# Double-buffering the split attention context in the closing slots, with the output projection, context splits and transposes reordered across PE, Act and Pool

A Trainium2 kernel in raw Bass, reviewed for correctness before it was run.

## The reference

~~~python
import numpy as np
import jax
import jax.numpy as jnp
def _softmax(x, axis=-1):
    return jax.nn.softmax(x, axis=axis)
def _gelu(x):
    return jax.nn.gelu(x, approximate=True)
def _silu(x):
    return jax.nn.silu(x)
def _sigmoid(x):
    return jax.nn.sigmoid(x)
def _layernorm(x, axis=-1, eps=1e-05):
    m = jnp.mean(x, axis=axis, keepdims=True)
    v = jnp.var(x, axis=axis, keepdims=True)
    return (x - m) / jnp.sqrt(v + eps)
def _scatter_add(tgt, idx, src, axis=0):
    return tgt.at[idx].add(src)
def _segment_sum(src, seg, n):
    return jax.ops.segment_sum(src, seg, n)
kernel_name = 'mk_sandwich_d1_jaxref_r4_5beb32'
def setup_inputs(seed: int=0):
    np.random.seed(seed)
    _w = jnp.asarray
    def _L0_attn_setup():
        import jax, jax.numpy as jnp
        import numpy as np
        B, S, D = (2, 512, 256)
        H, P = (16, 64)
        NUM_OUT = 256
        key = jax.random.key(seed)
        ks = jax.random.split(key, 9)
        sc = 0.05
        return {'x': jax.random.normal(ks[0], (B, S, D), jnp.float32), 'q_w': jax.random.normal(ks[1], (H, P, D), jnp.float32) * sc, 'q_b': jax.random.normal(ks[2], (H, 1, P), jnp.float32) * sc, 'k_w': jax.random.normal(ks[3], (H, P, D), jnp.float32) * sc, 'k_b': jax.random.normal(ks[4], (H, 1, P), jnp.float32) * sc, 'v_w': jax.random.normal(ks[5], (H, P, D), jnp.float32) * sc, 'v_b': jax.random.normal(ks[6], (H, 1, P), jnp.float32) * sc, 'l_w': jax.random.normal(ks[7], (NUM_OUT, P * H), jnp.float32) * sc, 'l_b': jax.random.normal(ks[8], (1, NUM_OUT), jnp.float32) * sc}
    _L0_attn_in = _L0_attn_setup()
    def _L0_ffn_setup():
        import jax, jax.numpy as jnp
        import numpy as np
        DIM = 256
        def _reference_tuple_inner(x, W_r, W_k, W_v, mu_r, mu_k):
            B, T, C = x.shape
            x_prev = jnp.concatenate([jnp.zeros((B, 1, C), x.dtype), x[:, :-1, :]], axis=1)
            xr = mu_r * x + (1.0 - mu_r) * x_prev
            xk = mu_k * x + (1.0 - mu_k) * x_prev
            r = jax.nn.sigmoid(jnp.einsum('btc,dc->btd', xr, W_r))
            k = jnp.einsum('btc,dc->btd', xk, W_k)
            k_act = jnp.square(jax.nn.relu(k))
            out = r * jnp.einsum('btc,dc->btd', k_act, W_v)
            new_state = x[:, -1, :]
            return (out, new_state)
        key = jax.random.key(seed)
        ks = jax.random.split(key, 6)
        B, T, C = (8, 512, DIM)
        x = jax.random.normal(ks[0], (B, T, C), dtype=jnp.float32)
        s = 1.0 / np.sqrt(C)
        W_r = jax.random.uniform(ks[1], (C, C), jnp.float32, -s, s)
        W_k = jax.random.uniform(ks[2], (C, C), jnp.float32, -s, s)
        W_v = jax.random.uniform(ks[3], (C, C), jnp.float32, -s, s)
        mu_r = jax.random.uniform(ks[4], (C,), jnp.float32)
        mu_k = jax.random.uniform(ks[5], (C,), jnp.float32)
        return {'x': x, 'W_r': W_r, 'W_k': W_k, 'W_v': W_v, 'mu_r': mu_r, 'mu_k': mu_k}
    _L0_ffn_in = _L0_ffn_setup()
    _d = {'L0_attn_x': _L0_attn_in['x'], 'L0_attn_q_w': _L0_attn_in['q_w'], 'L0_attn_q_b': _L0_attn_in['q_b'], 'L0_attn_k_w': _L0_attn_in['k_w'], 'L0_attn_k_b': _L0_attn_in['k_b'], 'L0_attn_v_w': _L0_attn_in['v_w'], 'L0_attn_v_b': _L0_attn_in['v_b'], 'L0_attn_l_w': _L0_attn_in['l_w'], 'L0_attn_l_b': _L0_attn_in['l_b'], 'L0_ffn_W_r': _L0_ffn_in['W_r'], 'L0_ffn_W_k': _L0_ffn_in['W_k'], 'L0_ffn_W_v': _L0_ffn_in['W_v'], 'L0_ffn_mu_r': _L0_ffn_in['mu_r'], 'L0_ffn_mu_k': _L0_ffn_in['mu_k']}
    _x0 = _d['L0_attn_x']
    _d['L0_attn_x'] = jax.random.normal(jax.random.fold_in(jax.random.key(seed), 1), (8, 1024, 256), dtype=_x0.dtype)
    del _x0
    return _d
def reference(L0_attn_x, L0_attn_q_w, L0_attn_q_b, L0_attn_k_w, L0_attn_k_b, L0_attn_v_w, L0_attn_v_b, L0_attn_l_w, L0_attn_l_b, L0_ffn_W_r, L0_ffn_W_k, L0_ffn_W_v, L0_ffn_mu_r, L0_ffn_mu_k):
    def _L0_attn_ref(x, q_w, q_b, k_w, k_b, v_w, v_b, l_w, l_b):
        import jax, jax.numpy as jnp
        import numpy as np
        B, S, D = (2, 512, 256)
        H, P = (16, 64)
        NUM_OUT = 256
        q = jnp.einsum('bsd,hpd->bhsp', x, q_w) + q_b
        k = jnp.einsum('bsd,hpd->bhsp', x, k_w) + k_b
        v = jnp.einsum('bsd,hpd->bhsp', x, v_w) + v_b
        scores = jnp.einsum('bhqp,bhkp->bhqk', q, k) / jnp.sqrt(jnp.float32(P))
        attn = jax.nn.softmax(scores, axis=2)
        ctx = jnp.einsum('bhqk,bhkp->bqhp', attn, v)
        concat = ctx.reshape(ctx.shape[0], ctx.shape[1], H * P)
        out = concat @ l_w.T + l_b
        return out
    def _L0_ffn_ref(x, W_r, W_k, W_v, mu_r, mu_k):
        import jax, jax.numpy as jnp
        import numpy as np
        DIM = 256
        def _reference_tuple_inner(x, W_r, W_k, W_v, mu_r, mu_k):
            B, T, C = x.shape
            x_prev = jnp.concatenate([jnp.zeros((B, 1, C), x.dtype), x[:, :-1, :]], axis=1)
            xr = mu_r * x + (1.0 - mu_r) * x_prev
            xk = mu_k * x + (1.0 - mu_k) * x_prev
            r = jax.nn.sigmoid(jnp.einsum('btc,dc->btd', xr, W_r))
            k = jnp.einsum('btc,dc->btd', xk, W_k)
            k_act = jnp.square(jax.nn.relu(k))
            out = r * jnp.einsum('btc,dc->btd', k_act, W_v)
            new_state = x[:, -1, :]
            return (out, new_state)
        return _reference_tuple_inner(x, W_r, W_k, W_v, mu_r, mu_k)[0]
    x = L0_attn_x
    x = x + _layernorm(_L0_attn_ref(_layernorm(x, axis=-1), L0_attn_q_w, L0_attn_q_b, L0_attn_k_w, L0_attn_k_b, L0_attn_v_w, L0_attn_v_b, L0_attn_l_w, L0_attn_l_b), axis=-1)
    x = x + _layernorm(_L0_ffn_ref(_layernorm(x, axis=-1), L0_ffn_W_r, L0_ffn_W_k, L0_ffn_W_v, L0_ffn_mu_r, L0_ffn_mu_k), axis=-1)
    return x
_drawn_inputs = setup_inputs
def setup_inputs(seed=0):
    import zlib
    import numpy as np
    out = dict(_drawn_inputs(seed))
    spreads = {}
    factors = {}
    for name, (base, spread) in spreads.items():
        noise = np.random.default_rng([zlib.crc32(name.encode()), seed]).standard_normal(out[name].shape)
        drawn = base * np.exp(spread * noise) if base else spread * noise
        out[name] = jnp.asarray(drawn.astype(out[name].dtype))
    for name, factor in factors.items():
        out[name] = (out[name] * factor).astype(out[name].dtype)
    return out
~~~

## The kernel before

This version passed the check below.

Parts that the change does not touch are left out, as marked.

~~~python
from contextlib import ExitStack
import concourse.bass as bass
from concourse import mybir
F32 = mybir.dt.float32
F32R = mybir.dt.float32r
ALU = mybir.AluOpType
ACT = mybir.ActivationFunctionType
AX = mybir.AxisListType
P = 128
HALF = 512
EPS = 1e-5
def attention_ffn_block(nc, x, wqk, bqk, wv, vb, wl, lb, ffn, mu, out, v_scr, c_scr):
    tokens, D = x.shape
    PAIRS = wqk.shape[0] - 1
    HP = PAIRS * P
    Dh = P // 2
    S = 1024
    B = tokens // S
    KT = S // P
    DC = D // P
    SLOTS = B * PAIRS
    assert PAIRS == 8 and KT == 8 and DC == 2 and S == 2 * HALF and B >= 3
# ... lines 23 to 26 left out
    with ExitStack() as ctx:
        def sb(name, shape, dt=F32):
            return ctx.enter_context(nc.sbuf_tensor(name, shape, dt))
        def sem(name):
            return ctx.enter_context(nc.semaphore(name))
# ... lines 32 to 75 left out
        score = [ctx.enter_context(nc.psum_tensor(f"score{h}", [P, S], F32)) for h in range(2)]
        context = ctx.enter_context(nc.psum_tensor("context", [P, S], F32))
        side = [ctx.enter_context(nc.psum_tensor(f"side{j}", [P, HALF], F32)) for j in range(2)]
# ... lines 79 to 95 left out
        v_scaled_done, lo_first, lo_done, w_lo_done, c_lo_done, ka_lo_done, mix_lo_done = sems(
            "v_scaled_done lo_first lo_done w_lo_done c_lo_done ka_lo_done mix_lo_done")
        rstd_in, rstd_att, rstd_x1, rstd_ff = sems("rstd_in rstd_att rstd_x1 rstd_ff")
        x_in_dma, w_raw_dma, x_res_dma, c_in_dma, v_pair_dma, v_out_dma, q_dma = sems(
# ... lines 100 to 102 left out
        IN = "stats mean norm high low v0 v1".split()
        POST = "bias stats mean norm x1 x1_stats x1_mean y".split()
        MIX = "diff mix high".split()
        TAIL = "square high gate product stats mean norm out".split()
        FF = "relu exp sum".split()
        AHEAD = {
            "pe": ((context_done, 2), (xn_transposed, 1), (v_done, 2), (qk_done, 4), (att_done, 1),
                   (y_transposed, 1), (ffr_done, 1), (ffv_done, 1)),
            "dve": ((in_step, len(IN)), (post_step, len(POST)), (mix_step, len(MIX)), (tail_step, 2 * len(TAIL))),
            "act": ((exp_done, 2), (xt_done, 1), (c_out_done, 1)),
            "pool": ((v_scaled_done, 8), (lo_done, 2), (w_lo_done, 1), (c_lo_done, 1), (ka_lo_done, 1)),
            "sp": ((v_out_dma, 16), (q_dma, 32), (c_out_dma, 16), (out_dma, 16)),
        }
        sp_passed, pool_passed, act_passed, dve_passed = sems("sp_passed pool_passed act_passed dve_passed")
        def exp_at(i, kt, h):
            return i * 16 + (kt * 2 + h + 3)
        def context_at(i, kt):
            return i * 8 + (kt + 3)
        def in_at(i, step):
            return i * len(IN) + (IN.index(step) + 1 + len(IN))
        def post_at(n, step):
            return n * len(POST) + (POST.index(step) + 1 + len(POST))
        def mix_at(n, step):
            return n * len(MIX) + (MIX.index(step) + 1 + len(MIX))
        def tail_at(n, step):
            return n * len(TAIL) + (TAIL.index(step) + 1 + 2 * len(TAIL))
        def ff_at(n, step):
            return n * len(FF) + (FF.index(step) + 1)
        def y_at(n, step):
            return n * 2 + step
        QK = (("k", 0), ("q", 0), ("q", 1), ("k", 1))
        def f_at(n, u):
            return n * 4 + (u + 1)
        def hi_at(n, u):
            return n * 4 + (u + 1)
        def lo_at(n, u):
            return n * 4 + (u + 3)
        def qk_at(n, u):
            return n * 4 + (u + 5)
        def v_at(i, c):
            return i * 2 + (c + 3)
        class Slot:
            def __init__(self, i, b, p, par, qk=True, pre=True, post=True, tail=True, more=True):
                self.i, self.b, self.p, self.par, self.more = i, b, p, par, more
                self.qk, self.pre, self.post, self.tail = qk, pre, post, tail
        def walk(fori, first_tiles, slot, last_slot):
            first_tiles()
            with fori(0, 4) as q:
                for par in range(2):
                    slot(Slot(q * 2 + par, 0, q * 2 + par, par, post=False, tail=False))
            slot(Slot(8, 1, 0, 0, tail=False))
            slot(Slot(9, 1, 1, 1))
            with fori(0, 3) as q:
# ... lines 156 to 162 left out
            with fori(0, 3) as q:
                for par in range(2):
                    slot(Slot(q * 2 + (first + par), B - 1, q * 2 + par, par, pre=False))
            slot(Slot(first + 6, B - 1, 6, 0, pre=False))
            slot(Slot(first + 7, B - 1, 7, 1, pre=False, qk=False, more=False))
            last_slot(first, first - 1, None, 1)
            with fori(0, 3) as q:
                for par in range(2):
                    last_slot(q * 2 + (first + 1 + par), q * 2 + (first + par), q * 2 + (first - 1 + par), par)
            last_slot(first + 7, first + 6, first + 5, 0, more=False)
            last_slot(None, SLOTS - 1, SLOTS - 2, 1)
            last_slot(None, None, SLOTS - 1, 0)
        def halves(c):
            return slice(c * HALF, (c + 1) * HALF)
        def head_rows(h):
            return slice(h * Dh, (h + 1) * Dh)
        raw = e_ring[:, :, :].rearrange("p a c -> p (a c)")
        raw_wl = raw[:, 0:2 * S].rearrange("p (g d) -> p g d", d=D)
        raw_ffn = raw[:, 2 * S:2 * S + 3 * DC * D].rearrange("p (w c) -> p w c", w=3)
        raw_x = raw[:, 2 * S:4 * S].rearrange("p (t d) -> p t d", d=D)
        def first_tile(t):
            return raw_x[:, t, :]
        def first_bank(t, c):
            return (context, score[1])[t % 2][:, halves(c)]
        def first_transposed(t):
            bank = side[t - 6][:, :] if t >= 6 else (score[0], score[1], context)[t // 2][:, halves(t % 2)]
            return bank[:, 0:D]
        SIDE0, SIDE1, LAST_K, LAST_R, LAST_Y = range(5)
        banks = [side[0][:, :], side[1][:, :], context[:, 0:HALF], context[:, HALF:S], score[0][:, 0:HALF]]
        OUT_PARTS = ((0, 2), (2, 5), (5, 8))
        block = ctx.enter_context(nc.Block())
        @block.sync
        def _(sp):
            for s, n in AHEAD["sp"]:
                sp.sem_inc(s, n)
            for g in range(2):
                sp.dma_start(first_tile(slice(4 * g, 4 * g + 4)),
                             x_tiles[4 * g:4 * g + 4].rearrange("n p d -> p n d")).then_inc(first_x_dma[g], 16)
            sp.dma_start(e_ring[:, 0:2, :], wv).then_inc(wv_dma, 16)
            sp.dma_start(v_bias[:, :], vb.partition_broadcast(P)).then_inc(bias_dma, 16)
            sp.dma_start(qk_bias[:, :, :], bqk).then_inc(bias_dma, 16)
            sp.dma_start(l_bias[:, :], lb.partition_broadcast(P)).then_inc(bias_dma, 16)
            sp.dma_start(mu_sb[:, :, :], mu).then_inc(bias_dma, 16)
            def load_x(i):
                sp.wait_ge(xn_transposed, i + 1)
                sp.sem_inc(sp_passed, 1)
                sp.dma_start(x_n[:, :], x_tiles[i + 8]).then_inc(x_in_dma, 16)
            def load_w(n, pair):
                sp.wait_ge(w_lo_done, n + 1)
                sp.sem_inc(sp_passed, 1)
                sp.dma_start(w_raw[:, :, :], wqk[pair]).then_inc(w_raw_dma, 16)
# ... lines 214 to 235 left out
            def load_context(n, stored):
                sp.wait_ge(c_lo_done, n + 1)
                sp.sem_inc(sp_passed, 1)
                sp.wait_ge(c_out_dma, stored)
                sp.sem_inc(sp_passed, 1)
                sp.dma_start(c_in[:, :, :], c_scr_tiles[n]).then_inc(c_in_dma, 16)
            def load_residual(n, par):
                sp.wait_ge(tail_step, tail_at(n - 2, "out"))
# ... lines 244 to 263 left out
            def slot(s):
# ... lines 265 to 272 left out
                if s.pre:
                    store_v(s.i, s.b + 1, s.p)
                    sp.wait_ge(v_out_dma, s.i * 16 + 32)
                    sp.sem_inc(sp_passed, 1)
                if s.more:
                    load_v(s.i + 1, 1 - s.par)
                if s.qk:
                    move_k(s.i + 1, 1 - s.par, 0)
                    move_q(s.i + 1, 1 - s.par)
            def last_slot(n, a, o, par, more=True):
                if n is not None and o is None:
                    load_context(n, 16 * SLOTS + 16)
                if n is not None and more:
                    load_context(n + 1, 16 * SLOTS + 16)
                if n is not None:
# ... lines 288 to 293 left out
        def _(pool):
# ... lines 295 to 304 left out
            pool.wait_ge(pool_ready, 2)
            def low(out, full, high):
                return pool.tensor_tensor(out, full, high.bitcast(F32), ALU.subtract)
            def power(row, sem_, at, done, n):
                pool.wait_ge(sem_, at)
# ... lines 310 to 315 left out
            def split_w(n):
# ... lines 317 to 319 left out
                pool.sem_inc(pool_passed, 1)
                low(w_lo[:, :, :], w_raw[:, :, :], w_hi[:, :, :]).then_inc(w_lo_done, 1)
            def split_qk(n, par, u):
                pool.wait_ge(hi_done, hi_at(n, u))
# ... lines 324 to 327 left out
                    pool.sem_inc(pool_passed, 1)
                for h, done in enumerate((lo_first, lo_done)):
                    rows = head_rows(h)
                    if kind == "q":
                        low(q_lo[rows, halves(c)], qk_f[rows, u % 2, :],
                            q_st[rows, par, h, halves(c)]).then_inc(done, 1)
                    else:
                        low(k_sw[rows, par, h, halves(c)], qk_f[rows, u % 2, :],
                            k_st[rows, par, h, halves(c)]).then_inc(done, 1)
                    pool.wait_ge(done, n * 4 + (u + 1) if h == 0 else lo_at(n, u))
                    pool.sem_inc(pool_passed, 1)
            def scale_v(s, kt):
                pool.wait_ge(inv_done, s.i * 8 + (kt + 1))
                pool.sem_inc(pool_passed, 1)
                if kt == 0:
                    pool.wait_ge(v_pair_dma, s.i * 16 + 16)
                    pool.sem_inc(pool_passed, 1)
                pool.tensor_tensor(v_scaled[:, kt % 2, :].rearrange("p (h c) -> p h c", h=2),
                                   v_pair[:, s.par, kt, :].rearrange("p (h c) -> p h c", h=2),
                                   e_inv[:, kt % 2, :].unsqueeze(2).broadcast_to([P, 2, Dh]),
                                   ALU.mult).then_inc(v_scaled_done, 1)
            def split_context(n):
                pool.wait_ge(c_hi_done, n + 1)
                pool.sem_inc(pool_passed, 1)
                pool.wait_ge(att_done, n + 1)
                pool.sem_inc(pool_passed, 1)
                low(c_lo[:, :, :], c_in[:, :, :], c_hi[:, :, :]).then_inc(c_lo_done, 1)
            def split_ka(n):
                pool.wait_ge(tail_step, tail_at(n, "high"))
                pool.sem_inc(pool_passed, 1)
                low(ka_lo[:, :, :], k_sq[:, :, :], ka_hi[:, :, :]).then_inc(ka_lo_done, 1)
            def split_mix(n):
                pool.wait_ge(mix_step, mix_at(n, "high"))
                pool.sem_inc(pool_passed, 1)
                low(mix_lo[:, :, :, :], mix[:, :, :, :], mix_hi[:, :, :, :]).then_inc(mix_lo_done, 1)
            def first_tiles():
                for g in range(2):
                    tiles = slice(4 * g, 4 * g + 4)
                    pool.wait_ge(first_moments, 4 * g + 4)
                    pool.tensor_tensor(first_eps[:, tiles].unsqueeze(2), first_mean[:, tiles, 1:2],
                                       eps[:, :].unsqueeze(1).broadcast_to([P, 4, 1]),
                                       ALU.add).then_inc(first_power, 1)
                    pool.wait_ge(first_power, 2 * g + 1)
                    pool.tensor_tensor(first_rstd[:, tiles], first_eps[:, tiles], neg_half[:, :].broadcast_to([P, 4]),
                                       ALU.pow).then_inc(first_power, 1)
                split_w(0)
                for u in range(3):
                    split_qk(0, 0, u)
# ... lines 376 to 383 left out
            def slot(s):
                n, o = s.i - 8, s.i - 9
                for kt in range(KT):
# ... lines 387 to 395 left out
                    if kt == 2 and s.qk:
                        split_w(s.i + 1)
                    if kt == 2 and s.post:
                        split_context(n)
                    if kt == 3 and s.tail:
                        split_mix(o)
                    if kt == 5 and s.tail:
                        split_ka(o)
                    if 3 <= kt <= 5 and s.qk:
                        split_qk(s.i + 1, 1 - s.par, kt - 3)
                    if kt == 6 and s.tail:
                        power_ff(o)
            def last_slot(n, a, o, par, more=True):
                if n is not None and o is None:
                    split_context(n)
                if a is not None:
                    power_att(a)
                if o is not None:
                    split_ka(o)
                if a is not None:
                    power_x1(a)
                if o is not None:
                    power_ff(o)
                if a is not None:
                    split_mix(a)
                if n is not None and more:
                    split_context(n + 1)
            walk(pool.Fori, first_tiles, slot, last_slot)
        @block.scalar
        def _(act):
            for s, n in AHEAD["act"]:
                act.sem_inc(s, n)
            act.wait_ge(bias_dma, 64)
            act.activation(qk_bias[:, 0, :], qk_bias[:, 0, :], ACT.Copy, scale=Dh ** -0.5).then_inc(bias_ready, 1)
            act.wait_ge(bias_ready, 1)
            def high_w(n):
                act.wait_ge(w_raw_dma, n * 16 + 16)
                act.wait_ge(qk_done, qk_at(n - 1, 3))
                act.activation(w_hi[:, :, :], w_raw[:, :, :], ACT.Copy).then_inc(w_hi_done, 1)
            def keep_xt(i, buf, t):
                act.wait_ge(in_step, in_at(i, "low"))
                act.sem_inc(act_passed, 1)
                for dst, src in ((xt_hi, xn_hi), (xt_lo, xn_lo)):
                    last = act.activation(dst[:, buf, :, bass.ts(t, P)], src[:, :, :].bitcast(F32), ACT.Copy)
                last.then_inc(xt_done, 1)
            def full_qk(n, pair, u):
                act.wait_ge(qk_done, qk_at(n, u))
                act.wait_ge(lo_done, lo_at(n, u - 2))
                act.sem_inc(act_passed, 1)
                act.activation(qk_f[:, u % 2, :], side[1][:, :], ACT.Identity,
                               bias=qk_bias[:, "qk".index(QK[u][0]), bass.ds(pair, 1)],
                               scale=Dh ** -0.5 if QK[u][0] == "q" else 1.0).then_inc(f_done, 1)
            def high_qk(n, par, u):
                kind, c = QK[u]
                act.wait_ge(f_done, f_at(n, u))
                for h in range(2):
                    last = act.activation((q_st if kind == "q" else k_st)[head_rows(h), par, h, halves(c)],
                                          qk_f[head_rows(h), u % 2, :], ACT.Copy)
                last.then_inc(hi_done, 1)
            def exps(i, kt):
                for h in range(2):
# ... lines 457 to 466 left out
            def ff_gate(n, bank):
# ... lines 468 to 470 left out
                act.wait_ge(ff_step, ff_at(n, "exp"))
                act.activation(gate[:, :], gate[:, :], ACT.Copy, bias=1.0).then_inc(ff_step, 1)
            def keep_y(n, t, bank):
                act.wait_ge(mix_step, mix_at(n - 1, "mix"))
                act.sem_inc(act_passed, 1)
                act.activation(y_t[:, :, 0:1], y_t[:, :, P:P + 1], ACT.Copy,
                               scale=not_first[:, bass.ds(t, 1)]).then_inc(y_step, 1)
                act.wait_ge(y_transposed, n + 2)
                act.wait_ge(y_step, y_at(n, 1))
                act.activation(y_t[:, :, 1:P + 1], banks[bank][:, 0:D].rearrange("p (c t) -> p c t", c=DC),
                               ACT.Copy).then_inc(y_step, 1)
            def keep_context(i):
                act.wait_ge(context_done, context_at(i, 7))
                act.wait_ge(c_out_dma, i * 16 + 16)
                act.activation(c_out[:, :], context[:, :], ACT.Copy).then_inc(c_out_done, 1)
            def store_context(i, b, p):
                act.wait_ge(c_out_done, i + 2)
# ... lines 488 to 492 left out
            def first_tiles():
                high_w(0)
                for t in range(KT):
                    act.wait_ge(first_t, t + 1)
                    act.activation(xt_hi[:, 0, :, bass.ts(t, P)],
                                   first_transposed(t).rearrange("p (c t) -> p c t", c=DC),
                                   ACT.Copy).then_inc(first_high, 1)
                act.wait_ge(wv_dma, 16)
                act.activation(wv_hi[:, :, :], e_ring[:, 0:2, :], ACT.Copy).then_inc(wv_high, 1)
                for u in range(3):
                    full_qk(0, 0, u)
                    high_qk(0, 0, u)
                act.wait_ge(wl_dma, 16)
                act.activation(wl_hi[:, :, :], raw_wl, ACT.Copy).then_inc(weights_high, 1)
                act.wait_ge(ffn_dma, 16)
                act.activation(ffn_hi[:, :, :, :].rearrange("p w c d -> p w (c d)"), raw_ffn,
                               ACT.Copy).then_inc(weights_high, 1)
                act.wait_ge(weights_split, 1)
                for d in first_v_dma:
                    act.wait_ge(d, 16 * KT // 2)
                exps(0, 0)
            def slot(s):
                n, o = s.i - 8, s.i - 9
                for kt in range(KT):
# ... lines 517 to 519 left out
                    if kt == 2 and s.tail:
                        keep_y(o, s.p, SIDE0)
                    if kt == 4 and s.tail:
                        ff_relu(o, SIDE0)
                    if kt == 5 and s.tail:
                        ff_gate(o, SIDE0)
                    if 3 <= kt <= 5 and s.qk:
                        full_qk(s.i + 1, s.p + 1, kt - 3)
                        high_qk(s.i + 1, 1 - s.par, kt - 3)
                    if kt < KT - 1:
                        exps(s.i, kt + 1)
                    elif s.more:
                        exps(s.i + 1, 0)
                    if kt == 1 and s.pre:
                        keep_xt(s.i, (s.b + 1) % 2, s.p)
                    if kt == 1 and s.qk:
                        high_w(s.i + 1)
                keep_context(s.i)
                store_context(s.i, s.b, s.p)
                if s.tail:
                    store_out(o)
            def high_context(n):
                act.wait_ge(c_in_dma, n * 16 + 16)
                act.wait_ge(att_done, n + 1)
                act.activation(c_hi[:, :, :], c_in[:, :, :], ACT.Copy).then_inc(c_hi_done, 1)
            def last_slot(n, a, o, par, more=True):
                if n is not None and o is None:
                    high_context(n)
                if o is not None:
                    ff_relu(o, LAST_K)
                    ff_gate(o, LAST_R)
                if n is not None and more:
                    high_context(n + 1)
                if a is not None:
                    keep_y(a, a - (SLOTS - 9), LAST_Y)
                if o is not None:
                    store_out(o)
            walk(act.Fori, first_tiles, slot, last_slot)
        @block.vector
        def _(dve):
            for s, n in AHEAD["dve"]:
                dve.sem_inc(s, n)
            dve.memset(y_t[:, :, :], 0.0)
            def high(out, full):
                return dve.tensor_copy(out, full)
            def low(out, full, high_part):
                return dve.tensor_tensor(out, full, high_part.bitcast(F32), ALU.subtract)
            def moments(row, src, sem_, at_src, at_stats):
                if at_src is not None:
                    dve.wait_ge(sem_, at_src)
                dve.bn_stats(stats[:, row, :], src).then_inc(sem_, 1)
                dve.wait_ge(sem_, at_stats)
                dve.sem_inc(dve_passed, 1)
                dve.bn_aggr(mean_var[:, row, :], stats[:, row, :]).then_inc(sem_, 1)
            def normalise(out, src, row):
                return dve.tensor_scalar(out, src, mean_var[:, row, 0:1], rstd[:, row:row + 1],
                                         ALU.subtract, ALU.mult)
            def in_moments(i):
# ... lines 578 to 582 left out
            def in_split(i):
# ... lines 584 to 588 left out
                dve.wait_ge(in_step, in_at(i, "high"))
                low(xn_lo[:, :, :], xn, xn_hi[:, :, :]).then_inc(in_step, 1)
            def in_v(i, c):
                dve.wait_ge(v_done, v_at(i, c))
# ... lines 593 to 596 left out
            def maxima(i, kt):
                for h in range(2):
                    dve.wait_ge(scores_done, i * 16 + (kt * 2 + h + 1))
                    dve.reduce_max(neg_max[:, kt % 2, h:h + 1], score[h][:, :], AX.X,
                                   negate=True).then_inc(max_done, 1)
            def inverse(i, kt):
                dve.wait_ge(exp_done, exp_at(i, kt, 1))
                dve.reciprocal(e_inv[:, kt % 2, :], e_sum[:, kt % 2, :]).then_inc(inv_done, 1)
            def post_high_context(n):
                dve.wait_ge(c_in_dma, n * 16 + 16)
                dve.wait_ge(att_done, n + 1)
                high(c_hi[:, :, :], c_in[:, :, :]).then_inc(c_hi_done, 1)
            def post_attention(n):
                dve.wait_ge(att_done, n + 2)
                dve.wait_ge(y_transposed, n + 1)
                dve.tensor_tensor(att[:, :], side[0][:, 0:D], l_bias[:, :], ALU.add).then_inc(post_step, 1)
# ... lines 613 to 623 left out
            def post_mix(n):
# ... lines 625 to 629 left out
                for w in range(2):
                    for c in range(DC):
                        last = dve.scalar_tensor_tensor(mix[:, w, c, :], mix[:, 1, c, :], mu_sb[:, w, c:c + 1],
                                                        y_t[:, c, 0:P], ALU.mult, ALU.add)
                last.then_inc(mix_step, 1)
                dve.wait_ge(mix_step, mix_at(n, "mix"))
                high(mix_hi[:, :, :, :], mix[:, :, :, :]).then_inc(mix_step, 1)
# ... lines 637 to 656 left out
            def first_tiles():
# ... lines 658 to 670 left out
                for t in range(KT):
                    dve.wait_ge(first_high, t + 1)
                    low(xt_lo[:, 0, :, bass.ts(t, P)], first_transposed(t).rearrange("p (c t) -> p c t", c=DC),
                        xt_hi[:, 0, :, bass.ts(t, P)]).then_inc(first_low, 1)
                dve.wait_ge(wv_high, 1)
                low(wv_lo[:, :, :], e_ring[:, 0:2, :], wv_hi[:, :, :]).then_inc(wv_split, 1)
                dve.wait_ge(bias_dma, 64)
                for t in range(KT):
# ... lines 679 to 692 left out
            def slot(s):
                n, o = s.i - 8, s.i - 9
                for kt in range(KT):
# ... lines 696 to 712 left out
                    if kt < KT - 1:
                        maxima(s.i, kt + 1)
                    elif s.more:
                        maxima(s.i + 1, 0)
                    if kt == 0 and s.pre:
# ... lines 718 to 726 left out
                    if kt == 5 and s.tail:
                        tail_gate(o)
            def last_slot(n, a, o, par, more=True):
                if a is not None:
                    post_attention(a)
# ... lines 732 to 747 left out
        def _(pe):
# ... lines 749 to 751 left out
            def take(bank, *freed):
                for done, at in busy[bank]:
                    pe.wait_ge(done, at)
                busy[bank] = list(freed)
            def split_product(out, pairs, first=True, last=True):
                terms = [t for a_hi, a_lo, b_hi, b_lo in pairs
                         for t in ((a_hi, b_hi), (a_hi, b_lo), (a_lo, b_hi))]
                for k, (a, b) in enumerate(terms):
                    mm = pe.matmul(out, a, b, start=first and k == 0, stop=last and k == len(terms) - 1)
                return mm
            def transpose_xn(i):
                take(0, (in_step, in_at(i, "low")))
                pe.wait_ge(in_step, in_at(i, "norm"))
                for c in range(DC):
                    mm = pe.transpose(side[0][:, bass.ts(c, P)], x_n[:, bass.ts(c, P)], ident[:, :])
                mm.then_inc(xn_transposed, 1)
            def project_v(i, c):
                take(1 - c, (in_step, in_at(i, ("v0", "v1")[c])))
                pe.wait_ge(in_step, in_at(i, "low"))
                split_product(side[1 - c][:, :],
                              [(xn_hi[:, k, :], xn_lo[:, k, :], wv_hi[:, k, halves(c)], wv_lo[:, k, halves(c)])
                               for k in range(DC)]).then_inc(v_done, 1)
            def project_qk(n, u):
# ... lines 775 to 778 left out
                kind, half = QK[u]
                w = slice(0, P) if kind == "q" else slice(P, 2 * P)
                buf = (n // 8) % 2
                split_product(side[1][:, :],
                              [(w_hi[:, k, w], w_lo[:, k, w], xt_hi[:, buf, k, halves(half)],
                                xt_lo[:, buf, k, halves(half)]) for k in range(DC)]).then_inc(qk_done, 1)
            def scores(i, par, kt):
                if kt == 0:
                    pe.wait_ge(q_dma, i * 32 + 64)
                    pe.wait_ge(k_dma[0], i * 64 + 64)
                if kt == KT // 2:
                    pe.wait_ge(k_dma[1], i * 64 + 64)
                for h in range(2):
                    pe.wait_ge(exp_done, i * 16 + (kt * 2 + h + 1))
                    for c in range(2):
                        for k in (k_st, k_sw):
                            mm = pe.matmul(score[h][:, halves(c)], k[:, par, h, bass.ts(kt, P)],
                                           q_st[:, par, h, halves(c)], start=k is k_st, stop=k is k_sw)
                    mm.then_inc(scores_done, 1)
            def weighted(i, kt):
                if kt == 0:
                    pe.wait_ge(c_out_done, i + 1)
                pe.wait_ge(v_scaled_done, i * 8 + (kt + 9))
                for c in range(2):
                    for h in range(2):
                        mm = pe.matmul(context[head_rows(h), halves(c)], v_scaled[:, kt % 2, head_rows(h)],
                                       e_ring[:, (2 * kt + h) % 4, halves(c)], start=kt == 0, stop=kt == KT - 1)
                mm.then_inc(context_done, 1)
            def project_out(n, part):
                if part == 0:
                    take(SIDE0, (post_step, post_at(n, "bias")))
                    pe.wait_ge(c_lo_done, n + 2)
                mm = split_product(side[0][:, 0:D],
                                   [(c_hi[:, g, :], c_lo[:, g, :], wl_hi[:, g, :], wl_lo[:, g, :])
                                    for g in range(*OUT_PARTS[part])], first=part == 0, last=part == 2)
                if part == 2:
                    mm.then_inc(att_done, 1)
            def transpose_y(n, bank):
                take(bank, (y_step, y_at(n, 2)))
                pe.wait_ge(post_step, post_at(n, "y"))
                for c in range(DC):
                    mm = pe.transpose(banks[bank][:, bass.ts(c, P)], att[:, bass.ts(c, P)], ident[:, :])
                mm.then_inc(y_transposed, 1)
            def feed_k(n, bank):
                take(bank, (ff_step, ff_at(n, "relu")))
                pe.wait_ge(mix_lo_done, n + 1)
                for d in range(DC):
                    mm = split_product(banks[bank][:, bass.ts(d, P)],
                                       [(ffn_hi[:, 1, c, bass.ts(d, P)], ffn_lo[:, 1, c, bass.ts(d, P)],
                                         mix_hi[:, 1, c, :], mix_lo[:, 1, c, :]) for c in range(DC)])
# ... lines 829 to 840 left out
            def first_tiles():
# ... lines 842 to 852 left out
                for t in range(KT):
                    for c in range(2):
                        if t >= 2:
                            pe.wait_ge(first_out, 2 * (t - 2) + c + 1)
                        split_product(first_bank(t, c),
                                      [(xt_hi[:, 0, k, bass.ts(t, P)], xt_lo[:, 0, k, bass.ts(t, P)],
                                        wv_hi[:, k, halves(c)], wv_lo[:, k, halves(c)])
                                       for k in range(DC)]).then_inc(first_v, 1)
                pe.wait_ge(first_out, 2 * KT)
                scores(0, 0, 0)
            def slot(s):
                n, o = s.i - 8, s.i - 9
                busy[SIDE0] = [(post_step, post_at(o, "bias")) if s.tail else (in_step, in_at(s.i - 1, "v1"))]
                busy[SIDE1] = [(tail_step, tail_at(o - 1, "product")), (f_done, f_at(s.i, 2))][not s.tail:]
                for kt in range(KT):
                    if kt < KT - 1:
                        scores(s.i, s.par, kt + 1)
                    elif s.more:
                        scores(s.i + 1, 1 - s.par, 0)
                    weighted(s.i, kt)
                    if kt == 0:
                        project_qk(s.i, 3)
                    if kt == 0 and s.pre:
                        transpose_xn(s.i)
                    if kt == 1 and s.pre:
                        project_v(s.i, 0)
                    if kt == 1 and s.tail:
                        transpose_y(o, SIDE0)
                    if kt == 2 and s.pre:
                        project_v(s.i, 1)
                    if 2 <= kt <= 4 and s.qk:
                        project_qk(s.i + 1, kt - 2)
                    if kt == 3 and s.tail:
                        feed_k(o, SIDE0)
                    if kt == 4 and s.tail:
                        feed_r(o, SIDE0)
                    if kt == 5 and s.tail:
                        feed_v(o, SIDE1)
                    if kt >= 5 and s.post:
                        project_out(n, kt - 5)
            def last_slot(n, a, o, par, more=True):
                if n is not None:
                    busy[SIDE0] = [(post_step, post_at(a, "bias"))]
                if n is not None and o is None:
                    for part in range(3):
                        project_out(n, part)
                if o is not None:
                    busy[SIDE1] = [(tail_step, tail_at(o - 1, "product"))]
                    busy[LAST_K] = [(ff_step, ff_at(o - 1, "relu")), (c_out_done, SLOTS + 1)]
                    busy[LAST_R] = [(ff_step, ff_at(o - 1, "exp")), (c_out_done, SLOTS + 1)]
                    feed_k(o, LAST_K)
                    feed_r(o, LAST_R)
                if n is not None and o is not None:
                    for part in range(3):
                        project_out(n, part)
                if o is not None:
                    feed_v(o, SIDE1)
                if a is not None:
                    busy[LAST_Y] = [(y_step, y_at(a - 1, 2)), (exp_done, exp_at(SLOTS - 1, KT - 1, 1))]
                    transpose_y(a, LAST_Y)
            walk(pe.Fori, first_tiles, slot, last_slot)
def kernel(**inputs):
    import numpy as np
    import concourse.bacc as bacc
    from concourse.bass_utils import run_bass_kernel_spmd as run
    f = {k.replace("L0_", ""): np.asarray(v) for k, v in inputs.items()}
    x = f["attn_x"]
    B, S, D = x.shape
    H, Dh, _ = f["attn_q_w"].shape
    pairs, chunks = H * Dh // P, D // P
    def chunked(w):
        return w.T.reshape(chunks, P, -1).transpose(1, 0, 2)
    def by_pair(w):
        return chunked(w.reshape(H * Dh, D)).reshape(P, chunks, pairs, P).transpose(2, 0, 1, 3)
    wqk = np.concatenate([by_pair(f["attn_q_w"]), by_pair(f["attn_k_w"])], axis=-1)
    bqk = np.stack([f["attn_q_b"].reshape(pairs, P).T, f["attn_k_b"].reshape(pairs, P).T], axis=1)
    laid = {
        "x": x.reshape(B * S, D),
        "wqk": np.concatenate([wqk, wqk[:1]]),
        "bqk": np.concatenate([bqk, bqk[:, :, :1]], axis=-1),
        "wv": chunked(f["attn_v_w"].reshape(H * Dh, D)),
        "vb": f["attn_v_b"].reshape(H * Dh),
# ... lines 935 to 939 left out
    laid = {k: np.ascontiguousarray(v) for k, v in laid.items()}
    nc = bacc.Bacc("TRN2", target_bir_lowering=False, num_devices=1)
    aps = {k: nc.dram_tensor(f"in_{k}", v.shape, F32, kind="ExternalInput").ap() for k, v in laid.items()}
    out = nc.dram_tensor("out", (B * S, D), F32, kind="ExternalOutput").ap()
    v_scr = nc.dram_tensor("v_scr", (B, pairs, P, S // P, P), F32, kind="Internal").ap()
    c_scr = nc.dram_tensor("c_scr", (B, S // P, P, pairs, P), F32, kind="Internal").ap()
    attention_ffn_block(nc, out=out, v_scr=v_scr, c_scr=c_scr, **aps)
    r = run(nc, [{f"in_{k}": v for k, v in laid.items()}], core_ids=[0])
    return r.results[0]["out"].reshape(B, S, D)
~~~

## The change

In the closing slots, the high and low parts of the context alternate between `c_hi`/`c_lo` and a half of `xt_hi`/`xt_lo` that the last batch no longer needs. Act and Pool can then prepare context n+1 while PE still projects context n, so their wait on `att_done` is relaxed by one projection. Act now splits the next context before the feed-forward activations, and Pool does so before `power_ff`. PE runs two parts of the output projection, then `feed_v` and `transpose_y`, then the last part, so that it has work while the vector chain runs.

~~~diff
--- before.py
+++ after.py
@@ -188,8 +188,12 @@
             bank = side[t - 6][:, :] if t >= 6 else (score[0], score[1], context)[t // 2][:, halves(t % 2)]
             return bank[:, 0:D]
         SIDE0, SIDE1, LAST_K, LAST_R, LAST_Y = range(5)
         banks = [side[0][:, :], side[1][:, :], context[:, 0:HALF], context[:, HALF:S], score[0][:, 0:HALF]]
+        def context_parts(odd):
+            if odd:
+                return [t[:, B % 2, 0, :].rearrange("p (g c) -> p g c", c=P) for t in (xt_hi, xt_lo)]
+            return c_hi[:, :, :], c_lo[:, :, :]
         OUT_PARTS = ((0, 2), (2, 5), (5, 8))
         block = ctx.enter_context(nc.Block())
         @block.sync
         def _(sp):
@@ -345,14 +349,15 @@
                 pool.tensor_tensor(v_scaled[:, kt % 2, :].rearrange("p (h c) -> p h c", h=2),
                                    v_pair[:, s.par, kt, :].rearrange("p (h c) -> p h c", h=2),
                                    e_inv[:, kt % 2, :].unsqueeze(2).broadcast_to([P, 2, Dh]),
                                    ALU.mult).then_inc(v_scaled_done, 1)
-            def split_context(n):
+            def split_context(n, last=False, odd=0):
+                c_hi, c_lo = context_parts(odd)
                 pool.wait_ge(c_hi_done, n + 1)
                 pool.sem_inc(pool_passed, 1)
-                pool.wait_ge(att_done, n + 1)
+                pool.wait_ge(att_done, n if last else n + 1)
                 pool.sem_inc(pool_passed, 1)
-                low(c_lo[:, :, :], c_in[:, :, :], c_hi[:, :, :]).then_inc(c_lo_done, 1)
+                low(c_lo, c_in[:, :, :], c_hi).then_inc(c_lo_done, 1)
             def split_ka(n):
                 pool.wait_ge(tail_step, tail_at(n, "high"))
                 pool.sem_inc(pool_passed, 1)
                 low(ka_lo[:, :, :], k_sq[:, :, :], ka_hi[:, :, :]).then_inc(ka_lo_done, 1)
@@ -413,14 +418,14 @@
                 if o is not None:
                     split_ka(o)
                 if a is not None:
                     power_x1(a)
+                if n is not None and more:
+                    split_context(n + 1, True, par)
                 if o is not None:
                     power_ff(o)
                 if a is not None:
                     split_mix(a)
-                if n is not None and more:
-                    split_context(n + 1)
             walk(pool.Fori, first_tiles, slot, last_slot)
         @block.scalar
         def _(act):
             for s, n in AHEAD["act"]:
@@ -537,20 +542,20 @@
                 keep_context(s.i)
                 store_context(s.i, s.b, s.p)
                 if s.tail:
                     store_out(o)
-            def high_context(n):
+            def high_context(n, odd):
                 act.wait_ge(c_in_dma, n * 16 + 16)
-                act.wait_ge(att_done, n + 1)
-                act.activation(c_hi[:, :, :], c_in[:, :, :], ACT.Copy).then_inc(c_hi_done, 1)
+                act.wait_ge(att_done, n)
+                act.activation(context_parts(odd)[0], c_in[:, :, :], ACT.Copy).then_inc(c_hi_done, 1)
             def last_slot(n, a, o, par, more=True):
                 if n is not None and o is None:
-                    high_context(n)
+                    high_context(n, 0)
+                if n is not None and more:
+                    high_context(n + 1, par)
                 if o is not None:
                     ff_relu(o, LAST_K)
                     ff_gate(o, LAST_R)
-                if n is not None and more:
-                    high_context(n + 1)
                 if a is not None:
                     keep_y(a, a - (SLOTS - 9), LAST_Y)
                 if o is not None:
                     store_out(o)
@@ -803,9 +808,10 @@
                     for h in range(2):
                         mm = pe.matmul(context[head_rows(h), halves(c)], v_scaled[:, kt % 2, head_rows(h)],
                                        e_ring[:, (2 * kt + h) % 4, halves(c)], start=kt == 0, stop=kt == KT - 1)
                 mm.then_inc(context_done, 1)
-            def project_out(n, part):
+            def project_out(n, part, odd=0):
+                c_hi, c_lo = context_parts(odd)
                 if part == 0:
                     take(SIDE0, (post_step, post_at(n, "bias")))
                     pe.wait_ge(c_lo_done, n + 2)
                 mm = split_product(side[0][:, 0:D],
@@ -892,25 +898,24 @@
                         project_out(n, kt - 5)
             def last_slot(n, a, o, par, more=True):
                 if n is not None:
                     busy[SIDE0] = [(post_step, post_at(a, "bias"))]
-                if n is not None and o is None:
-                    for part in range(3):
-                        project_out(n, part)
                 if o is not None:
                     busy[SIDE1] = [(tail_step, tail_at(o - 1, "product"))]
                     busy[LAST_K] = [(ff_step, ff_at(o - 1, "relu")), (c_out_done, SLOTS + 1)]
                     busy[LAST_R] = [(ff_step, ff_at(o - 1, "exp")), (c_out_done, SLOTS + 1)]
                     feed_k(o, LAST_K)
                     feed_r(o, LAST_R)
-                if n is not None and o is not None:
-                    for part in range(3):
-                        project_out(n, part)
+                if n is not None:
+                    for part in range(2):
+                        project_out(n, part, 1 - par)
                 if o is not None:
                     feed_v(o, SIDE1)
                 if a is not None:
                     busy[LAST_Y] = [(y_step, y_at(a - 1, 2)), (exp_done, exp_at(SLOTS - 1, KT - 1, 1))]
                     transpose_y(a, LAST_Y)
+                if n is not None:
+                    project_out(n, 2, 1 - par)
             walk(pe.Fori, first_tiles, slot, last_slot)
 def kernel(**inputs):
     import numpy as np
     import concourse.bacc as bacc
~~~

## The check

The check is the build for the chip, then a run in the instruction-level simulator with its race detector on. The run must end, and the outputs must be finite and agree with the reference within bounds. The ways it can end:

A. it passes
B. a data race: two accesses to the same memory (SBUF, PSUM or DRAM) that nothing orders, a PSUM bank conflict among them
C. a semaphore race: a wait that different increments can meet, or an increment or clear that is not ordered with a wait and can change what the wait sees
D. deadlock or hang: instructions wait on each other for ever, whether the build finds the cycle, the simulator stops, or the run times out
E. NaN or inf turns up in an output or on the way
F. wrong values: finite, but they differ from the reference by more than the check allows
G. a read of memory that was never written or still holds another tile's data, or an access out of bounds
H. the build refuses the kernel: no space, an operand or instruction that the hardware rules do not allow, or a check of the builder such as low-precision accumulation
I. the chip stops the program with an error

## The review, before the run

**Which buffer each trip uses.** `walk` calls `last_slot` with (n, par) = (56, 1), (57, 0), (58, 1) … (62, 1), (63, 0). PE reads with `1 - par`, so even n uses `c_hi`/`c_lo` and odd n uses the `xt` half. Act and Pool write n+1 with `par`, which gives 57→1 and 58→0. Writers and reader agree, and n = 56 uses 0 on every engine.

**The `xt` half.** `B % 2` is 0. Batch 7 reads half 1 through `buf = (n // 8) % 2`. Half 0 is last read by `project_qk(55, 3)` in slot 55. No `keep_xt` runs in batch 7, because `pre=False`. Act has since waited on later `qk_done` values, and Pool follows through `hi_done`. The view [P, 1024] → [P, 8, 128] matches `c_in`. Safe.

**`att_done` counts.** The semaphore is seeded with 1, and `project_out(k)` raises it to k+2. So `att_done >= n+1` means `project_out(n-1)` is finished, and `att_done >= n` means only `project_out(n-2)` is. The looser wait is right when context n-1 sits in the other buffer. For m = 58 it needs `project_out(56)`, the last reader of `c_hi`, and that holds. The same is true up to 63.

**The seam at n = 56, least trusted.** Context 55 was split in slot 63 into `c_hi`/`c_lo`, because ordinary slots use `odd=0`. Context 56 also goes to `c_hi`, through `high_context(n, 0)`. Two consecutive contexts therefore share a buffer here, and the writer needs `att_done >= 57`.

Pool keeps that wait, since `split_context(n)` has `last=False`. Act does not: `act.wait_ge(att_done, n)` is 56, which proves only `project_out(54)`. The old code waited for 57.

Other edges into that Act write:
- `c_in_dma >= 912` comes from `load_context(56)`. SP first waits `c_lo_done >= 57`, which is `split_context(55)`, early in slot 63. It also waits `c_out_dma >= 1040`, the store of slot 63.
- That store follows `keep_context(63)`, which waits `context_done` 514, reached by `weighted(63, 7)`.
- In PE's kt = 7 trip, `weighted(s.i, kt)` comes before `project_out(n, kt - 5)`. Parts 0 and 1 of `project_out(55)` are covered, but part 2 lies after the signalling matmul. It reads `c_hi[:, 5:8, :]`.
- In the code shown, every wait for `att_done` 57 comes too late to help: DVE's `post_attention(55)` and Pool's `split_context(56)` and `split_context(57)` in the closing slot, and Act's own `high_context(57)` after the write.

So Act's write of `c_hi` for context 56 and PE's read of `c_hi` groups 5 to 7 for context 55 have no order. In time the store and reload probably hide it: the Trainium skill's DMA page gives roughly 2 µs of fixed cost per transfer, against nine matmuls. The values would likely be right, but a detector that follows semaphore edges should report it.

**`c_in` and `c_hi_done`.** `load_context(n+1)` waits for `split_context(n)`, which itself waits for the high copy. DVE's increment for 55 precedes Act's for 56 through Pool, SP and the DMA. Safe.

**Deadlock.** `high_context(n+1)` needs `project_out(n-1)`, issued at the end of PE's previous closing slot, and a load issued before `load_residual`. Pool's `split_context(n+1)` needs only that Act copy and the same projection. `transpose_y(a)` needs DVE's y, which does not depend on `project_out(n)`. No cycle found; the hidden SP and DVE lines leave a little doubt.

**PSUM.** The split accumulation stays in `side[0]`. `feed_v` uses `side[1]`, and `transpose_y` uses `score[0]`, so no start flag clears the open group. Only part 2 raises `att_done`. Safe.

**Build and numerics.** The views index and bitcast as before, `par` is a Python integer, and the arithmetic is unchanged.

Chances: A 15%, B 74%, C 3%, D 4%, E 0.5%, F 1.5%, G 0.5%, H 1.3%, I 0.2%.

Forecast: B.

## The result

The version failed with a data race.

~~~text
RaceCondition: Single-core race (core 0)
WRITE(c_hi) without proper synchronization with prior op READ(c_hi) which is PE instruction #11343, but this WRITE is only synchronized with PE instructions through #11341.
Prior Instruction I-11640 :  PE Matmult out=[dt.float32@side0_set:[[512, 128], [1, 256]]] in=[dt.float32r@wl_lo_set+1280:[[2048, 128], [1, 256]], dt.float32r@c_hi_set+640:[[1024, 128], [1, 128]]] start_tensor_calc=False stop_tensor_calc=False tile_size=(128, 128) tile_position=(0, 0) 
Current Instruction I-5263 : ACT Activation wait:S[att_done]>=56 out=[dt.float32r@c_hi_set:[[1024, 128], [1, 1024]]] in=[dt.float32@c_in_set:[[1024, 128], [1, 1024]], 0, 1, 0] func=ActivationFunctionType.Copy  update:S[c_hi_done]++1
~~~

## The repair

A later version passed the same check. Against the failing version:

~~~diff
--- before.py
+++ after.py
@@ -537,27 +537,27 @@
                         exps(s.i + 1, 0)
                     if kt == 1 and s.pre:
                         keep_xt(s.i, (s.b + 1) % 2, s.p)
                     if kt == 1 and s.qk:
                         high_w(s.i + 1)
                 keep_context(s.i)
                 store_context(s.i, s.b, s.p)
                 if s.tail:
                     store_out(o)
-            def high_context(n, odd):
+            def high_context(n, at, odd):
                 act.wait_ge(c_in_dma, n * 16 + 16)
-                act.wait_ge(att_done, n)
+                act.wait_ge(att_done, at)
                 act.activation(context_parts(odd)[0], c_in[:, :, :], ACT.Copy).then_inc(c_hi_done, 1)
             def last_slot(n, a, o, par, more=True):
                 if n is not None and o is None:
-                    high_context(n, 0)
+                    high_context(n, n + 1, 0)
                 if n is not None and more:
-                    high_context(n + 1, par)
+                    high_context(n + 1, n + 1, par)
                 if o is not None:
                     ff_relu(o, LAST_K)
                     ff_gate(o, LAST_R)
                 if a is not None:
                     keep_y(a, a - (SLOTS - 9), LAST_Y)
                 if o is not None:
                     store_out(o)
             walk(act.Fori, first_tiles, slot, last_slot)
         @block.vector
~~~

## Why

The fault is the pair `high_context(n, 0)` and `act.wait_ge(att_done, n)` on the first closing trip, n = 56.

**What the relaxed wait proves.** `att_done` is seeded with 1 by `AHEAD`, and only part 2 of each `project_out` raises it. After `project_out(k)` it stands at k+2. A wait for n therefore proves `project_out(n-2)`, and a wait for n+1 proves `project_out(n-1)`.

By itself, waiting for n is enough only when context n-1 lies in the other buffer. That holds for 57 to 63, which alternate through `context_parts`. It fails for 56. Slot 63 splits and projects context 55 in `c_hi`/`c_lo`, since `project_out(n, kt - 5)` leaves `odd=0`, and `high_context(n, 0)` puts context 56 into the same `c_hi`. Act now waits for 56, which proves `project_out(54)`. The version before the change waited for 57.

**The message.** The writer prints `wait:S[att_done]>=56`, which is the n = 56 call, and its output is the whole of `c_hi`. The prior read has `c_hi_set+640`; 640/128 is group 5. It also has `wl_lo_set+1280`; 1280/256 is group 5 again. In `split_product` that is the term `(a_hi, b_lo)` of group 5, the second of the nine matmuls of part 2. The output is `side0` with both start and stop False, which agrees. By the semaphore count the projection is that of context 55.

In PE's code for slot 63 at kt = 7, `weighted(s.i, kt)` comes first and `project_out(n, kt - 5)` after it. Act had waited in `keep_context(63)` for `context_done` 2 + 64·8 = 514, raised by the last matmul of that `weighted`. The store, SP's wait for `c_out_dma` 1040 and the reload add nothing later on PE. So Act knows PE up to that matmul.

The tool says "only synchronized with PE instructions through #11341" and names #11343. If the numbers are consecutive, #11341 is the last `weighted` matmul, #11342 the term with `wl_hi`, and #11343 the term named. #11341 and #11342 are not printed, so this is an inference that fits.

**The repair.** `high_context` takes its threshold as `at`. The line that cures is `high_context(n, n + 1, 0)`: for n = 56 Act waits for 57, raised by the last matmul of `project_out(55)`. All reads of `c_hi` for context 55 then precede the write. This is a real order, not a silenced check. It brings no cycle: `project_out(55)` precedes all closing trips in PE's code and does not need context 56.

`high_context(n + 1, n + 1, par)` keeps the values that the failing version already had for contexts 57 to 63; it only fits the new signature. Pool is untouched, because `split_context(n)` without `last` already waited for 57.

The evidence does not settle why the tool names #11343 rather than another unordered read. It also does not show whether any value was spoilt in that run.

## On a chip

The order is missing on a chip too: the Trainium skill's "Trainium Architecture — The Big Picture" says the engines run in parallel and synchronise only through semaphores, so Act could overwrite groups 5 to 7 of context 55 in `c_hi` while PE still reads them, giving wrong rows with no error. By the code, a store and a reload of the context stand between the last `weighted` matmul and Act's write, while PE has nine matmuls of the projection of context 55 left, so harm is unlikely in practice. That estimate was not run.

## The review in hindsight

The review was right in letter and place. The step that decided it was reading the seam apart from the alternating trips: "Two consecutive contexts therefore share a buffer here, and the writer needs `att_done >= 57`." It then tried the other edges into the write and stopped each one in PE's code order. "Parts 0 and 1 of `project_out(55)` are covered, but part 2 lies after the signalling matmul" fits what the tool reports: the read named is in group 5, the first group of part 2.

It also kept Pool apart from Act, noting that `split_context(n)` has `last=False`; the repair leaves Pool alone. Its remark that the values would likely be right remains untested, since the run shows only the race.

## What to carry to other kernels

When a buffer becomes two and its reuse wait is relaxed by one, check the first trip by itself: the earlier phase may have left its last data in the same copy, and there the old, stricter threshold is still needed. Turn each threshold into the instruction that raises it, seed included. When another chain of semaphores seems to cover the gap, find the last instruction on the reading engine that it proves, and see whether any read comes after it in code order. The time that a DMA round trip in between takes is not an order, neither for the race detector nor on a chip.
